# A change to a kernel

A Trainium2 kernel in Tile for eight cores. Each change is traced through the code before it is run; then its result is given, and at the end why.

## The inputs

From the reference program:

~~~python
kernel_name = 'mk_seq_preln_d1_jaxref_r2_0fa339'
~~~

The reference program's inputs, by name, type and shape, before any split over the cores:

~~~text
L0_attn_x: bfloat16 [2, 4096, 512]
L0_attn_ln_gamma: bfloat16 [512]
L0_attn_ln_beta: bfloat16 [512]
L0_attn_W_in: bfloat16 [2048, 512]
L0_attn_conv_w: bfloat16 [1024, 1, 4]
L0_attn_conv_b: bfloat16 [1024]
L0_attn_A_log: bfloat16 [1024, 16]
L0_attn_D_param: bfloat16 [1024]
L0_attn_W_xproj: bfloat16 [33, 1024]
L0_attn_W_dt: bfloat16 [1024, 33]
L0_attn_b_dt: bfloat16 [1024]
L0_attn_W_out: bfloat16 [512, 1024]
L0_ffn_cond: bfloat16 [4, 2048, 256]
L0_ffn_mask: bfloat16 [4, 2048]
L0_ffn_W_shared: bfloat16 [512, 512]
L0_ffn_W_expert: bfloat16 [512, 512]
L0_ffn_W_gate: bfloat16 [512, 7]
L0_ffn_bias: bfloat16 [512]
~~~

## The kernel

This version passes the check below. Parts that the changes do not touch are left out, as marked.

~~~python
from concourse import mybir
import concourse.bass as bass
DT = mybir.dt
ALU = mybir.AluOpType
ACTF = mybir.ActivationFunctionType
AX = mybir.AxisListType
BF = DT.bfloat16
FP = DT.float32
T = 512
NCH = 8
NS = 16
EPS = 1e-5
LIMIT = 9.9
def input_shard_spec():
    return {}
def clamped_layer(tc, ins, out):
    import contextlib
    nc = tc.nc
    V, S, G, PE = nc.vector, nc.scalar, nc.gpsimd, nc.tensor
    x_in = ins["L0_attn_x"]
    xpd = nc.dram_tensor("clamp_xp", [128, 33], FP)
    with contextlib.ExitStack() as es:
        cp = es.enter_context(tc.tile_pool(name="c_const", bufs=1))
        wk = es.enter_context(tc.tile_pool(name="c_wk", bufs=1))
        pm = es.enter_context(tc.psum_pool(name="c_ps", bufs=3))
        def load(shape, src, name):
            t = cp.tile(shape, BF, name=name)
            nc.sync.dma_start(out=t[:], in_=src)
            return t
        def f32(t, shape, name):
            r = cp.tile(shape, FP, name=name)
            V.tensor_copy(out=r[:], in_=t[:])
            return r
        idf = cp.tile([128, 128], FP, name="c_idf")
        G.memset(idf[:], 1.0)
        G.affine_select(out=idf[:], in_=idf[:], pattern=[[-1, 128]], compare_op=ALU.is_equal,
                        fill=0.0, base=0, channel_multiplier=1)
        ident = cp.tile([128, 128], BF, name="c_ident")
        V.tensor_copy(out=ident[:], in_=idf[:])
        mhalf = cp.tile([128, 1], FP, name="c_mhalf")
# ... lines 41 to 49 left out
        fb = load([128, 512], ins["L0_ffn_bias"][:].partition_broadcast(128), "c_fb")
        A = cp.tile([128, 8, NS], FP, name="c_A")
        S.activation(A[:], al[:], ACTF.Exp)
        V.tensor_scalar(out=A[:], in0=A[:], scalar1=-1.0, scalar2=None, op0=ALU.mult)
        iA = cp.tile([128, 8, NS], FP, name="c_iA")
        V.tensor_scalar(out=iA[:], in0=A[:], scalar1=1e-8, scalar2=None, op0=ALU.add)
        V.reciprocal(out=iA[:], in_=iA[:])
        def transposed(nm, src, rows, cols, name):
# ... lines 58 to 60 left out
            nat = wk.tile([p, nr, cols], BF, name=f"{name}_n", tag="c_nat")
            nc.sync.dma_start(out=nat[:], in_=src.rearrange("(j p) k -> p j k", p=p))
            t = cp.tile([pk, nk, rows], BF, name=name)
            for k in range(nk):
                for j in range(nr):
                    tp = pm.tile([pk, p], BF, name="c_tp", tag="c_tp")
# ... lines 67 to 70 left out
        woT = transposed("out", ins["L0_attn_W_out"][:], 512, 1024, "c_woT")
        wsT = transposed("sh", ins["L0_ffn_W_shared"][:], 512, 512, "c_wsT")
# ... lines 73 to 75 left out
        h = cp.tile([128, 8, NS], FP, name="c_h")
        xpre = cp.tile([128, 8, 131], FP, name="c_xpre")
        def rows_of(ps_shape, lhs, rhs, n, name):
            ps = pm.tile(ps_shape, FP, name=name, tag="c_mm")
            for k in range(n):
                PE.matmul(ps[:], lhsT=lhs(k), rhs=rhs(k), start=(k == 0), stop=(k == n - 1))
            return ps
        def norm(src, dst, sc, off):
            bst = wk.tile([128, 6], FP, name="c_bst")
            V.bn_stats(out=bst[:], in_=src[:])
            mv = wk.tile([128, 2], FP, name="c_mv")
            V.bn_aggr(out=mv[:], in_=bst[:])
            rs = wk.tile([128, 1], FP, name="c_rs")
            V.tensor_scalar(out=rs[:], in0=mv[:, 1:2], scalar1=sc, scalar2=off, op0=ALU.mult, op1=ALU.add)
            G.tensor_tensor(out=rs[:], in0=rs[:], in1=mhalf[:], op=ALU.pow)
            V.tensor_scalar(out=dst[:], in0=src[:], scalar1=mv[:, 0:1], scalar2=rs[:, 0:1], op0=ALU.subtract, op1=ALU.mult)
        def tile_of_tokens(bb, t0):
            xt = wk.tile([128, 512], BF, name="c_xt")
            nc.sync.dma_start(out=xt[:], in_=x_in[bb, bass.ds(t0, 128), :])
            xn = wk.tile([128, 512], BF, name="c_xn")
            norm(xt, xn, 1.0 + EPS, EPS * EPS)
            xnT = wk.tile([128, 4, 128], BF, name="c_xnT")
            for k in range(4):
                tp = pm.tile([128, 128], BF, name="c_tp", tag="c_tp")
# ... lines 100 to 102 left out
            zs = wk.tile([128, 8, 128], FP, name="c_zs")
# ... lines 104 to 109 left out
            acc = wk.tile([128, 8, 128], FP, name="c_acc")
# ... lines 111 to 116 left out
            xs = wk.tile([128, 8, 128], BF, name="c_xs")
            S.activation(xs[:], acc[:], ACTF.Silu)
            ps = rows_of([128, 33], lambda k: xs[:, k, :], lambda k: wxT[:, k, :], 8, "c_px")
            xp = wk.tile([128, 33], FP, name="c_xp")
            V.tensor_copy(out=xp[:], in_=ps[:])
            nc.sync.dma_start(out=xpd[:], in_=xp[:])
            bc = wk.tile([128, 128, 33], FP, name="c_bc")
# ... lines 124 to 126 left out
            xpb = wk.tile([33, 128], BF, name="c_xpb")
            V.tensor_copy(out=xpb[:], in_=ps[:])
            dtt = wk.tile([128, 8, 128], FP, name="c_dt")
# ... lines 130 to 133 left out
            y = wk.tile([128, 8, 128], FP, name="c_y")
            W = 16
            for t1 in range(0, 128, W):
                ts = slice(t1, t1 + W)
                a = wk.tile([128, W, 8, NS], FP, name="c_a", bufs=2)
                v = wk.tile([128, W, 8, NS], FP, name="c_v", bufs=2)
                def over(t):
                    return t.unsqueeze(2).to_broadcast([128, W, NS])
                def state(t):
                    return t.unsqueeze(1).to_broadcast([128, W, NS])
# ... lines 144 to 159 left out
            yz = wk.tile([128, 8, 128], BF, name="c_yz")
# ... lines 161 to 165 left out
            x2 = wk.tile([128, 512], FP, name="c_x2")
            V.tensor_tensor(out=x2[:], in0=ps[:], in1=xt[:], op=ALU.add)
            xf = wk.tile([128, 512], BF, name="c_xf")
            norm(x2, xf, 1.0, EPS)
            xfT = wk.tile([128, 4, 128], BF, name="c_xfT")
            for k in range(4):
                tp = pm.tile([128, 128], BF, name="c_tp", tag="c_tp")
# ... lines 173 to 175 left out
            lg = wk.tile([128, 8], FP, name="c_lg")
            V.memset(lg[:], -3.0e38)
            V.tensor_copy(out=lg[:, 0:7], in_=ps[:])
            m8 = wk.tile([128, 8], FP, name="c_m8")
            V.max(out=m8[:], in_=lg[:])
            nm = wk.tile([128, 1], FP, name="c_nm")
            V.tensor_scalar(out=nm[:], in0=m8[:, 0:1], scalar1=-1.0, scalar2=None, op0=ALU.mult)
            e2 = wk.tile([128, 2], FP, name="c_e2")
            S.activation(e2[:], m8[:, 0:2], ACTF.Exp, bias=nm[:])
            den = wk.tile([128, 1], FP, name="c_den")
# ... lines 186 to 188 left out
            ws = wk.tile([128, 1], FP, name="c_ws")
# ... lines 190 to 194 left out
            ot = wk.tile([128, 512], BF, name="c_ot")
# ... lines 196 to 202 left out
def kernel(tc, ins, outs):
    nc = tc.nc
    V, S, G, PE = nc.vector, nc.scalar, nc.gpsimd, nc.tensor
# ... lines 206 to 210 left out
    xgd = [nc.dram_tensor(f"xgd{c}", [8, 128, 512], BF) for c in range(NCH)]
    cd = [nc.dram_tensor(f"cd{c}", [NS, T], BF) for c in range(NCH)]
    og = [nc.dram_tensor(f"og{c}", [8, 128, 512], BF) for c in range(NCH)]
    import contextlib
    fp = tc.tile_pool(name="flag", bufs=1)
    es0 = contextlib.ExitStack()
    flag = es0.enter_context(fp).tile([1, 1], DT.int32, name="flag")
    with contextlib.ExitStack() as es:
        cp = es.enter_context(tc.tile_pool(name="const", bufs=1))
        pers = es.enter_context(tc.tile_pool(name="pers", bufs=1))
        wk = es.enter_context(tc.tile_pool(name="wk", bufs=2))
        sm = es.enter_context(tc.tile_pool(name="sm", bufs=4))
        ap_ = es.enter_context(tc.tile_pool(name="ap", bufs=10))
        gp = es.enter_context(tc.tile_pool(name="gp", bufs=3))
        psw = es.enter_context(tc.psum_pool(name="psw", bufs=3))
        psy = es.enter_context(tc.psum_pool(name="psy", bufs=2))
        psm = es.enter_context(tc.psum_pool(name="psm", bufs=3))
        rvd = [nc.dram_tensor(f"rvd{c}", [128, 8, 256], BF) for c in range(NCH - 1)]
        flags = pers.tile([1, 8, 1], FP, name="flags")
        rlast = pers.tile([128, 8, 256], BF, name="rlast")
        recv = rvd + [rlast]
        xpd = [nc.dram_tensor(f"xpd{c}", [8, 32, T], BF) for c in range(NCH)]
        xpe = [nc.dram_tensor(f"xpe{c}", [8, 1, T], BF) for c in range(NCH)]
        es.enter_context(tc.manual_schedule(engines={mybir.EngineType.PE, mybir.EngineType.Activation,
                                                     mybir.EngineType.DVE, mybir.EngineType.Pool}))
        x0 = [wk.tile([128, 512], BF, name="x0", tag="xt", bufs=4) for j in range(4)]
        win = wk.tile([128, 4, 512], BF, name="win", tag="wnat", bufs=1)
# ... lines 238 to 242 left out
        def load(shape, src, name, eng=None, dt=BF):
            t = cp.tile(shape, dt, name=name)
            (eng or nc.sync).dma_start(out=t[:], in_=src)
            return t
        def own(nm):
            return ins[nm][bass.ds(q * 256, 256)]
        al = load([128, 2, NS], own("L0_attn_A_log").rearrange("(m p) n -> p m n", p=128), "al", nc.scalar)
        xown = [None] * 3
        for c in (1, 2):
            xown[c] = cp.tile([128, 512], BF, name=f"xown{c}")
# ... lines 253 to 257 left out
        wxp = cp.tile([33, 256], BF, name="wxp")
# ... lines 259 to 264 left out
        wout = load([128, 4, 256], ins["L0_attn_W_out"][:, bass.ds(q * 256, 256)].rearrange("(j p) d -> p j d", p=128), "wout")
        wg = load([128, 4, 7], ins["L0_ffn_W_gate"][:].rearrange("(k p) e -> p k e", p=128), "wg")
        fb = load([1, 512], ins["L0_ffn_bias"][:].rearrange("(o f) -> o f", o=1), "fb")
        idf = cp.tile([128, 128], FP, name="idf")
        ident = cp.tile([128, 128], BF, name="ident")
        G.memset(idf[:], 1.0)
        G.affine_select(out=idf[:], in_=idf[:], pattern=[[-1, 128]], compare_op=ALU.is_equal,
                        fill=0.0, base=0, channel_multiplier=1)
        mhalf = cp.tile([128, 4], FP, name="mhalf")
        V.memset(mhalf[:], -0.5)
        lgs = cp.tile([128, 8], FP, name="lgs")
        V.memset(lgs[:], -3.0e38)
        mone = cp.tile([128, 1], FP, name="mone")
        V.memset(mone[:], -1.0)
        ones1 = cp.tile([1, 128], BF, name="ones1")
        V.memset(ones1[:], 1.0)
        dmat = cp.tile([128, 65], BF, name="dmat")
        V.memset(dmat[:], 0.0)
        V.tensor_copy(out=ident[:], in_=idf[:])
# ... lines 284 to 287 left out
        hm = cp.tile([128, 2], FP, name="hm")
        V.tensor_reduce(out=hm[:], in_=idf[:].rearrange("p (h r) -> p h r", h=2), axis=AX.X, op=ALU.add)
        drep = cp.tile([128, 65, NS], BF, name="drep")
        def ln_tiles(xts, res):
            n = len(xts)
            mv = sm.tile([128, 4, 2], FP, name="mv")
            for i, xt in enumerate(xts):
                bst = sm.tile([128, 6], FP, name="bst")
                V.bn_stats(out=bst[:], in_=xt[:])
                V.bn_aggr(out=mv[:, i, :], in_=bst[:])
            vv = sm.tile([128, 4], FP, name="vv")
            V.tensor_scalar(out=vv[:, 0:n], in0=mv[:, 0:n, 1], scalar1=1.0 + EPS, scalar2=EPS * EPS,
                            op0=ALU.mult, op1=ALU.add)
            rs = sm.tile([128, 4], FP, name="rs")
            G.tensor_tensor(out=rs[:, 0:n], in0=vv[:, 0:n], in1=mhalf[:, 0:n], op=ALU.pow)
            yield
            for i, xt in enumerate(xts):
                xn = wk.tile([128, 512], BF, name="xn")
                V.tensor_scalar(out=xn[:], in0=xt[:], scalar1=mv[:, i, 0:1], scalar2=rs[:, i:i + 1],
                                op0=ALU.subtract, op1=ALU.mult)
                tp = psm.tile([128, 4, 128], BF, name="tp", tag="mm")
# ... lines 309 to 312 left out
        def f32(src, shape, name):
            t = cp.tile(shape, FP, name=name)
            V.tensor_copy(out=t[:], in_=src)
            return t
        A = cp.tile([128, 2, NS], FP, name="A")
        iA = cp.tile([128, 2, NS], FP, name="iA")
        Am = cp.tile([128, 2, NS], FP, name="Am")
        xm = pers.tile([128, NCH, 4], FP, name="xm")
        bTs = [pers.tile([128, 4, NS], BF, name=f"bT{c}") for c in range(NCH)]
        iAb = cp.tile([128, 2, NS], BF, name="iAb")
        iAr = cp.tile([128, 2, NS], FP, name="iAr")
        wt = cp.tile([128, 4, 4, 128], BF, name="wt")
        biasx = cp.tile([128, 4], FP, name="biasx")
        cdg = cp.tile([128, 2, 4, 128], BF, name="cdg")
        idg = cp.tile([128, 2, NS, 128], BF, name="idg")
        wxT = cp.tile([128, 2, 33], BF, name="wxT")
        sel = cp.tile([128, 32], BF, name="sel")
        selF = cp.tile([128, 32], FP, name="selF")
        wdBC = cp.tile([128, 2, 128], BF, name="wdBC")
        wd0 = cp.tile([4, 2, 128], BF, name="wd0")
        iAT = cp.tile([NS, 2, 128], BF, name="iAT")
        def prep_in():
            bps = psy.tile([128, 4], FP, name="bps", tag="yp0", bufs=1)
            for k in range(4):
                tp = psm.tile([128, 4, 128], BF, name="tp", tag="mm")
                for m in range(4):
                    PE.transpose(out=tp[:, m, :], in_=win[:, m, k * 128:(k + 1) * 128], identity=ident[:])
                wraw = wk.tile([128, 4, 128], BF, name="wraw", tag="ot", bufs=2)
# ... lines 341 to 347 left out
        def prep_conv():
            for m in range(2):
                for k in range(4):
                    V.tensor_scalar(out=cdg[:, m, k, :], in0=ident[:], scalar1=cwf[:, m, k:k + 1], scalar2=None, op0=ALU.mult)
            tp = psm.tile([128, 2, 34], BF, name="tpx", tag="mm")
            for m in range(2):
                PE.transpose(out=tp[:, m, 0:33], in_=wxp[:, m * 128:(m + 1) * 128], identity=ident[0:33, 0:33])
            V.tensor_copy(out=wxT[:], in_=tp[:, :, 0:33])
        def prep_A():
            S.activation(A[:], al[:], ACTF.Exp)
            V.tensor_scalar(out=A[:], in0=A[:], scalar1=-1.0, scalar2=None, op0=ALU.mult)
            V.tensor_scalar(out=iA[:], in0=A[:], scalar1=1e-8, scalar2=None, op0=ALU.add)
            V.reciprocal(out=iA[:], in_=iA[:])
            V.tensor_scalar(out=Am[:], in0=A[:], scalar1=0.001, scalar2=None, op0=ALU.mult)
            V.tensor_copy(out=iAb[:], in_=iA[:])
            V.tensor_copy(out=iAr[:], in_=iAb[:])
        def prep_x():
            V.tensor_reduce(out=selF[:], in_=idf[:].rearrange("p (r n) -> p n r", n=32), axis=AX.X, op=ALU.add)
            V.tensor_copy(out=sel[:], in_=selF[:])
            rp = wk.tile([128, 2, 132], BF, name="rep", bufs=1)
# ... lines 368 to 371 left out
            for wid, src, dst in ((128, lambda m: rp[:, m, 0:128], wdBC), (4, lambda m: rp[:, m, 128:132], wd0),
                                  (NS, lambda m: iAb[:, m, :], iAT)):
                tp = psm.tile([wid, 2, 128], BF, name="tpw", tag="mm")
# ... lines 375 to 377 left out
        woT = cp.tile([128, 2, 512], BF, name="woT")
        wsT = cp.tile([128, 4, 512], BF, name="wsT")
        weT = cp.tile([128, 4, 512], BF, name="weT")
        carry = [cp.tile([128, NS], BF, name=f"carry{m}") for m in range(2)]
        def late_weights():
            for m in range(2):
                for n in range(NS):
                    G.tensor_scalar(out=idg[:, m, n, :], in0=ident[:], scalar1=iAr[:, m, n:n + 1], scalar2=None, op0=ALU.mult)
        def ffn_weights():
            yield 0
            for i, (nm, dst) in enumerate((("L0_ffn_W_shared", wsT), ("L0_ffn_W_expert", weT))):
                src = wk.tile([128, 4, 512], BF, name="wffn", tag="wnat", bufs=1)
                nc.sync.dma_start(out=src[:], in_=ins[nm][:].rearrange("(j p) k -> p j k", p=128))
                yield 32 + i * 9
                for k in range(4):
                    tp = psm.tile([128, 4, 128], BF, name="tp", tag="mm")
                    for j in range(4):
                        PE.transpose(out=tp[:, j, :], in_=src[:, j, k * 128:(k + 1) * 128], identity=ident[:])
                    yield 33 + i * 9 + k
                    S.copy(dst[:, k, :], tp[:].rearrange("p a b -> p (a b)"))
            for m in range(2):
                tp = psm.tile([128, 4, 128], BF, name="tp", tag="mm")
                for j in range(4):
                    PE.transpose(out=tp[:, j, :], in_=wout[:, j, m * 128:(m + 1) * 128], identity=ident[:])
                yield 45 + m
                S.copy(woT[:, m, :], tp[:].rearrange("p a b -> p (a b)"))
        cc = es.enter_context(tc.collective(
            replica_groups=[list(range(8))],
            shared_outs=[t[:] for t in recv + xgd[1:] + xpd + xpe + og + [flags]], sems=4 * NCH + 1))
        sems = cc.sems
        st = [dict() for _ in range(NCH)]
        hold = [False]
        def fe0(c):
# ... lines 411 to 413 left out
            else:
                xt = wk.tile([128, 512], BF, name="xt", tag="xt", bufs=4)
                nc.sync.dma_start(out=xt[:], in_=x_in[bass.ds(b, 1), bass.ds(q * 128 + c * T, 128), :].rearrange("o p f -> (o p) f"))
            yield 4
            mv = sm.tile([128, 2], FP, name="mv1")
            bst = sm.tile([128, 6], FP, name="bst")
# ... lines 420 to 423 left out
            vv = sm.tile([128, 1], FP, name="vv1")
            V.tensor_scalar(out=vv[:], in0=mv[:, 1:2], scalar1=1.0 + EPS, scalar2=EPS * EPS, op0=ALU.mult, op1=ALU.add)
            rs = sm.tile([128, 1], FP, name="rs1")
            G.tensor_tensor(out=rs[:], in0=vv[:], in1=mhalf[:, 0:1], op=ALU.pow)
            yield 12
            xn = wk.tile([128, 512], BF, name="xn")
            V.tensor_scalar(out=xn[:], in0=xt[:], scalar1=mv[:, 0:1], scalar2=rs[:, 0:1], op0=ALU.subtract, op1=ALU.mult)
            yield 13
            tp = psm.tile([128, 4, 128], BF, name="tp", tag="mm")
# ... lines 433 to 435 left out
            snd = wk.tile([128, 512], BF, name="xsnd", bufs=1)
# ... lines 437 to 440 left out
            xnT = wk.tile([128, 4, 4, 128], BF, name="xnT", bufs=2)
# ... lines 442 to 444 left out
        def in_proj_x(c, f=None):
# ... lines 446 to 448 left out
            xpre = wk.tile([128, 2, T + 3], BF, name="xpre", bufs=2)
# ... lines 450 to 454 left out
            for m in range(2):
                ps = psm.tile([128, T], FP, name="ps_in", tag="mm")
# ... lines 457 to 464 left out
        def pre_x(c, fn=ACTF.Identity):
            d = st[c]
            yield 6
            xs = wk.tile([128, 2, T], BF, name="xs", bufs=3)
            d["xs"] = xs
            for m in range(2):
                ps = psm.tile([128, T], FP, name="ps_cv", tag="mm")
                for k in range(4):
                    PE.matmul(ps[:], lhsT=cdg[:, m, k, :], rhs=d["xpre"][:, m, k:k + T], start=(k == 0), stop=(k == 3))
                    if k == 1:
                        yield 2 * m + 7
                yield 2 * m + 8
                S.activation(xs[:, m, :], ps[:], fn, bias=cbf[:, m:m + 1])
        def pre_z(c, fn=ACTF.Identity):
            d = st[c]
            yield 10
            zs = wk.tile([128, 2, T], BF, name="zs", bufs=4)
            d["zs"] = zs
            for m in range(2):
                ps = psm.tile([128, T], FP, name="ps_z", tag="mm")
                for k in range(4):
                    PE.matmul(ps[:], lhsT=wt[:, k, 2 + m, :], rhs=d["xnT"][:, :, k, :], start=(k == 0), stop=(k == 3))
                    if k == 1:
                        yield 2 * m + 11
                yield 2 * m + 12
                S.activation(zs[:, m, :], ps[:], fn, bias=biasx[:, 2 + m:3 + m])
        def pre_dt(c, fn=ACTF.Identity):
            d = st[c]
            yield 14
            dtt = wk.tile([128, 2, T], FP, name="dtt")
            d["dt"] = dtt
            g, gD = d["g"]
            for m in range(2):
                ps = psm.tile([128, T], FP, name="ps_dt", tag="mm")
                PE.matmul(ps[:], lhsT=wdBC[:, m, :], rhs=g[:], start=True, stop=False)
                PE.matmul(ps[:], lhsT=wd0[:, m, :], rhs=gD[:], start=False, stop=True)
                yield 15 + m
                S.activation(dtt[:, m, :], ps[:], fn, bias=bdtf[:, m:m + 1])
        def act_group(cx, cz, cd_):
            yield 19
            if cx is not None:
                xs = st[cx]["xs"]
                S.activation(xs[:], xs[:], ACTF.Silu)
            for z in cz:
                zs = st[z]["zs"]
                S.activation(zs[:], zs[:], ACTF.Silu)
            hold[0] = True
            yield 21
            xp = xproj(cx) if cx is not None else None
            if xp is not None:
                next(xp)
                next(xp)
                next(xp)
            if cd_ is not None:
                dtt = st[cd_]["dt"]
                S.activation(dtt[:], dtt[:], ACTF.Softplus)
                st[cd_]["dtok"] = True
            hold[0] = False
            yield 25
            if xp is not None:
                run(xp)
        def silu_x(c):
            yield 5
            xs = st[c]["xs"]
            S.activation(xs[:], xs[:], ACTF.Silu)
        def xproj(c):
            d = st[c]
            yield 23
            xs = d["xs"]
            ps = psm.tile([33, T], FP, name="ps_xp", tag="mm")
            for m in range(2):
                PE.matmul(ps[:], lhsT=wxT[:, m, :], rhs=xs[:, m, :], start=(m == 0), stop=(m == 1))
            yield 24
            xpb = wk.tile([33, T], BF, name="xpb", bufs=1)
            S.copy(xpb[:], ps[:])
            sem = sems[4 * c + 1]
            n = cc.remote_dma_broadcast_einops(xpd[c][:], xpb[0:32, :], remote_sem=sem, repeat="R p f -> S R p f")
            n += cc.remote_dma_broadcast_einops(xpe[c][:], xpb[32:33, :], remote_sem=sem, repeat="R p f -> S R p f")
            yield 28
            cc.wait_inc(sem, n, acquire=[xpd[c][:], xpe[c][:]])
            g = wk.tile([128, T], BF, name="g")
            gd = wk.tile([4, T], BF, name="gd")
            d["g"] = [g, gd]
            nc.sync.dma_start(out=g[:], in_=xpd[c][bass.ds(b * 4, 4)].rearrange("r n t -> (r n) t"))
            nc.sync.dma_start(out=gd[:], in_=xpe[c][bass.ds(b * 4, 4)].rearrange("r n t -> (r n) t"))
        def x_tr(c):
            d = st[c]
            yield 1
            xs = d["xs"]
            tp = psm.tile([128, 4, 2, 128], BF, name="tp_xT", tag="mm")
            for i in range(4):
                for m in range(2):
                    PE.transpose(out=tp[:, i, m, :], in_=xs[:, m, i * 128:(i + 1) * 128], identity=ident[:])
            yield 2
            xT = wk.tile([128, 2, 4, 2, 128], BF, name="xT", bufs=3)
            S.activation(xT[:, 0], tp[:], ACTF.Copy, scale=hm[:, 0:1])
            if c == 0:
                V.tensor_scalar(out=xT[:, 1], in0=tp[:], scalar1=hm[:, 1:2], scalar2=None, op0=ALU.mult)
            else:
                S.activation(xT[:, 1], tp[:], ACTF.Copy, scale=hm[:, 1:2])
            d["xT"] = xT
            for i in range(4):
                yield 10 + i
                mj = wk.tile([128, 2, 2, 128], BF, name="mj", tag="jk", bufs=1)
                V.tensor_scalar(out=mj[:], in0=xT[:, :, i], scalar1=0.2785, scalar2=None, op0=ALU.max, op1=ALU.max,
                                accum_out=xm[:, c, i:i + 1])
        def fe2(c):
            d = st[c]
            yield 0
            g, gD = d["g"]
            psc = psm.tile([NS, T], FP, name="ps_c", tag="mm")
            PE.matmul(psc[:], lhsT=sel[:, 16:32], rhs=g[:], start=True, stop=True)
            psb = psm.tile([128, 4, NS], FP, name="ps_bt", tag="mm")
            for i in range(4):
                PE.matmul(psb[:, i, :], lhsT=g[:, i * 128:(i + 1) * 128], rhs=sel[:, 0:16], start=True, stop=True,
                          skip_group_check=True)
            yield 1
            crow = wk.tile([NS, T], BF, name="crow", bufs=1)
            S.copy(crow[:], psc[:])
            nc.sync.dma_start(out=cd[c][:], in_=crow[:])
            d["crow"] = crow
            bT = bTs[c]
            S.copy(bT[:], psb[:])
            yield 3
            bl = wk.tile([128, NS], BF, name="bl", bufs=3)
            V.tensor_tensor(out=bl[:], in0=drep[:, 64, :], in1=bT[:, 3, :], op=ALU.mult)
            d["bl"] = bl
            bd = wk.tile([128, 4, 65, NS], BF, name="bd")
            d["bd"] = bd
            for i in range(4):
                V.tensor_tensor(out=bd[:, i], in0=drep[:], in1=bT[:, i, :].unsqueeze(1).to_broadcast([128, 65, NS]), op=ALU.mult)
                yield 4 + i
        def fe3(c):
            d = st[c]
            yield 19
            g = d["g"][0]
            psb2 = psm.tile([NS, T], FP, name="ps_b", tag="mm")
            PE.matmul(psb2[:], lhsT=sel[:, 0:16], rhs=g[:], start=True, stop=True)
            yield 22
            crow = d["crow"]
            cbp = wk.tile([NS, T], BF, name="cbp", bufs=1)
            V.tensor_tensor(out=cbp[:], in0=psb2[:], in1=crow[:], op=ALU.mult)
            xg = wk.tile([128, 2, T], BF, name="xg", bufs=3)
            d["xg"] = xg
            yield 23
            for m in range(2):
                ps = psm.tile([128, T], FP, name="ps_g", tag="mm")
                PE.matmul(ps[:], lhsT=iAT[:, m, :], rhs=cbp[:], start=True, stop=True)
                yield 25 + 2 * m
                V.scalar_tensor_tensor(out=xg[:, m, :], in0=ps[:], scalar=dpf[:, m:m + 1], in1=d["xs"][:, m, :],
                                       op0=ALU.add, op1=ALU.mult)
        def load_cbc(c, ng):
            t = wk.tile([128, 4, T], BF, name="cbc", bufs=3)
            nc.sync.dma_start(out=t[:].rearrange("p n t -> p (n t)"),
                              in_=cd[c][ng * 4:ng * 4 + 4, :].rearrange("n t -> (n t)").partition_broadcast(128))
            st[c].setdefault("cbc", {})[ng] = t
        SL = [(c, ng, m, k) for c in range(NCH) for ng in range(4) for m in range(2) for k in range(4)]
        NSL = len(SL)
        LA, LW, LAG = 9, 2, 9
        at, wps, gts, cgs = {}, {}, {}, {}
        def emit_a(s):
            c, ng, m, k = SL[s]
            n = ng * 4 + k
            a = ap_.tile([128, T], FP, name="a")
            S.activation(a[:], st[c]["dt"][:, m, :], ACTF.Exp, scale=A[:, m, n:n + 1], bias=Am[:, m, n:n + 1])
            at[s] = a
        def emit_w(s):
# ... lines 632 to 634 left out
            wp = psw.tile([128, T], FP, name="wp")
# ... lines 636 to 645 left out
        def emit_scan(s):
# ... lines 647 to 649 left out
            if k == 0:
                gts[g] = gp.tile([128, 4, T], BF, name="gt")
# ... lines 652 to 654 left out
            if k % 2:
                if k == 1:
                    cgs[g] = gp.tile([128, 4, T], BF, name="cg", bufs=3)
# ... lines 658 to 660 left out
                E = V if c == NCH - 1 and ng == 3 and m == 1 else G
                E.tensor_tensor(out=cgs[g][:, ks, :], in0=gt[:, ks, :], in1=st[c]["cbc"][ng][:, ks, :], op=ALU.mult)
        def emit_y(s):
# ... lines 664 to 666 left out
            if n == 0:
                d[("yp", m)] = psy.tile([128, T], FP, name=f"yp{m}", bufs=1)
                if m == 0:
                    d["yz"] = wk.tile([128, 2, T], BF, name="yz")
# ... lines 671 to 674 left out
                def fin():
                    V.tensor_tensor(out=d["yz"][:, m, :], in0=yp[:], in1=d["zs"][:, m, :], op=ALU.mult)
                later.append([2, fin])
        later = []
        def run_later(all_=False):
            for e in list(later):
                e[0] -= 1
                if e[0] < 0 or all_:
                    later.remove(e)
                    e[1]()
        def be(c):
# ... lines 686 to 688 left out
            xr = wk.tile([128, 512], BF, name="xr", bufs=2)
            for h in range(2):
                nc.sync.dma_start(out=xr[h * 64:(h + 1) * 64, :], in_=x_in[h, bass.ds(pid * 64 + c * T, 64), :])
            yield 15
            snd = wk.tile([128, 8, 4, 64], BF, name="snd", tag="wnat", bufs=1)
            for j in range(4):
                ps = psm.tile([128, T], FP, name="ps_o", tag="mm")
                for m in range(2):
                    PE.matmul(ps[:], lhsT=woT[:, m, j * 128:(j + 1) * 128], rhs=d["yz"][:, m, :], start=(m == 0), stop=(m == 1))
                (V.tensor_copy if last and j % 2 else S.copy)(snd[:, :, j, :], ps[:].rearrange("p (s t) -> p s t", s=8))
                yield 16 + j
            n = cc.remote_dma_broadcast_einops(recv[c][:], snd[:].rearrange("p s j t -> p s (j t)"), remote_sem=sems[4 * c + 2],
                                               rearrange="R p S f -> S p R f")
            yield 27
# ... lines 703 to 705 left out
            else:
                rt = wk.tile([128, 8, 256], BF, name="rt", bufs=1)
                nc.sync.dma_start(out=rt[:], in_=recv[c][:])
            yield 30
            rv = rt[:].rearrange("p r (j t) -> p r j t", j=4)
            ps = psm.tile([128, 512], FP, name="ps_x2", tag="mm")
            PE.matmul(ps[:], lhsT=ident[:], rhs=xr[:], start=True, stop=False, skip_group_check=True)
            for h in range(2):
                for r in range(4):
                    for j in range(4):
                        PE.matmul(ps[h * 64:(h + 1) * 64, j * 128:(j + 1) * 128], lhsT=rv[:, h * 4 + r, j, :], rhs=ident[:],
                                  start=False, stop=(h == 1 and r == 3 and j == 3), skip_group_check=True)
                    if r % 2:
                        yield 30 + 2 * h + (r + 1) // 2
            x2 = wk.tile([128, 512], FP, name="x2", bufs=1)
            SE = V if fast else G
            nmu = sm.tile([128, 1], FP, name="nmu")
            rs = sm.tile([128, 1], FP, name="rs2")
            vv = sm.tile([128, 1], FP, name="vv2")
            xf = wk.tile([128, 512], BF, name="xf", bufs=1)
            if fast:
                bst = sm.tile([128, 6], FP, name="bst")
                mv = sm.tile([128, 2], FP, name="mv1")
# ... lines 729 to 734 left out
            else:
                s1 = sm.tile([128, 1], FP, name="s1")
                S.activation(x2[:], ps[:], ACTF.Identity, accum_out=s1[:])
                yield 36 if fast else 36
                G.tensor_scalar(out=nmu[:], in0=s1[:], scalar1=-1.0 / 512, scalar2=None, op0=ALU.mult)
                yield 36 if fast else 38
                jk = wk.tile([128, 512], BF, name="jk", bufs=1)
                s2 = sm.tile([128, 1], FP, name="s2")
                S.activation(jk[:], x2[:], ACTF.Square, bias=nmu[:], accum_out=s2[:])
                yield 36 if fast else 40
                G.tensor_scalar(out=vv[:], in0=s2[:], scalar1=1.0 / 512, scalar2=EPS, op0=ALU.mult, op1=ALU.add)
                G.tensor_tensor(out=rs[:], in0=vv[:], in1=mhalf[:, 0:1], op=ALU.pow)
                G.tensor_scalar(out=xf[:], in0=x2[:], scalar1=nmu[:, 0:1], scalar2=rs[:, 0:1], op0=ALU.add, op1=ALU.mult)
            yield 36 if fast else 43
            tp = psm.tile([128, 4, 128], BF, name="tp", tag="mm")
            for k in range(4):
                PE.transpose(out=tp[:, k, :], in_=xf[:, k * 128:(k + 1) * 128], identity=ident[:])
            yield 37 if fast else 44
            xfT = wk.tile([128, 4, 128], BF, name="xfT", bufs=1)
            S.copy(xfT[:], tp[:])
            yield 38 if fast else 45
            pg = psm.tile([128, 7], FP, name="ps_gate", tag="mm")
            for k in range(4):
                PE.matmul(pg[:], lhsT=xfT[:, k, :], rhs=wg[:, k, :], start=(k == 0), stop=(k == 3))
            yield 39 if fast else 46
            lg = lgs
            S.copy(lg[:, 0:7], pg[:])
            p1 = psm.tile([128, 512], FP, name="ps_sh", tag="mm")
            for k in range(4):
                PE.matmul(p1[:], lhsT=xfT[:, k, :], rhs=wsT[:, k, :], start=(k == 0), stop=False)
                if k == 1:
                    yield 40 if fast else 47
            PE.matmul(p1[:], lhsT=ones1[:], rhs=fb[:], start=False, stop=True)
            if not fast:
                yield 48
            m8 = sm.tile([128, 8], FP, name="m8")
            V.max(out=m8[:], in_=lg[:])
            nm = sm.tile([128, 1], FP, name="nm")
            SE.tensor_scalar(out=nm[:], in0=m8[:, 0:1], scalar1=-1.0, scalar2=None, op0=ALU.mult)
            yield 41 if fast else 50
            e2 = sm.tile([128, 2], FP, name="e2")
            S.activation(e2[:], m8[:, 0:2], ACTF.Exp, bias=nm[:])
            sh = wk.tile([128, 512], FP, name="sh", bufs=1)
            S.copy(sh[:], p1[:])
            p2 = psm.tile([128, 512], FP, name="ps_ex", tag="mm")
            for k in range(4):
                PE.matmul(p2[:], lhsT=xfT[:, k, :], rhs=weT[:, k, :], start=(k == 0), stop=(k == 3))
                if k == 1:
                    yield 42 if fast else 51
            yield 43 if fast else 53
            den = sm.tile([128, 1], FP, name="den")
# ... lines 786 to 790 left out
            ew = sm.tile([128, 2], FP, name="ew")
            SE.tensor_scalar(out=ew[:], in0=e2[:], scalar1=den[:, 0:1], scalar2=None, op0=ALU.mult)
            wsum = sm.tile([128, 1], FP, name="wsum")
            SE.tensor_tensor(out=wsum[:], in0=ew[:, 0:1], in1=ew[:, 1:2], op=ALU.add)
            SE.tensor_tensor(out=sh[:], in0=sh[:], in1=x2[:], op=ALU.add)
            yield 44 if fast else 57
            ot = wk.tile([128, 512], BF, name="ot")
            V.scalar_tensor_tensor(out=ot[:], in0=p2[:], scalar=wsum[:, 0:1], in1=sh[:], op0=ALU.mult, op1=ALU.add)
            n = cc.remote_dma_broadcast_einops(og[c][:], ot[:], remote_sem=sems[4 * c + 3], repeat="R p f -> S R p f")
            yield 48 if fast else 62
# ... lines 801 to 804 left out
        def run(g):
            for _ in g:
                pass
        xnT0 = wk.tile([128, 4, 4, 128], BF, name="xnT", bufs=2)
# ... lines 809 to 835 left out
        V.tensor_copy(out=drep[:], in_=dmat[:].unsqueeze(2).to_broadcast([128, 65, NS]))
# ... lines 837 to 864 left out
        def step(s):
            for e in list(streams):
                while e[0] <= s:
                    try:
                        e[0] = e[2] + next(e[1])
                    except StopIteration:
                        streams.remove(e)
                        break
        def start(g, base):
            streams.append([base + next(g), g, base])
        def bound():
            yield 2
            tp = psm.tile([NS, 2, 128], FP, name="ps_ia", tag="mm")
# ... lines 878 to 880 left out
            im = sm.tile([NS, 1], FP, name="im")
            V.tensor_reduce(out=im[:], in_=tp[:].rearrange("p a b -> p (a b)"), axis=AX.X, op=ALU.min)
            dg = sm.tile([NS, NS], FP, name="dg")
            V.tensor_scalar(out=dg[:], in0=idf[0:NS, 0:NS], scalar1=im[:, 0:1], scalar2=-1.0, op0=ALU.mult, op1=ALU.mult)
            o16 = sm.tile([NS, 128], FP, name="o16", bufs=1)
            V.memset(o16[:], 1.0)
            yield 4
            pr = psm.tile([128, NS], FP, name="ps_ir", tag="mm")
            PE.matmul(pr[:], lhsT=o16[:], rhs=dg[:], start=True, stop=True)
            yield 5
            ir = sm.tile([128, NS], FP, name="ir", bufs=1)
            V.tensor_copy(out=ir[:], in_=pr[:])
            bm = sm.tile([128, NCH, 4], FP, name="bm", bufs=1)
            ba = sm.tile([128, 4, NS], FP, name="ba", bufs=2)
            for c in range(NCH):
                G.tensor_tensor(out=ba[:], in0=bTs[c][:], in1=ir[:].unsqueeze(1).to_broadcast([128, 4, NS]), op=ALU.mult)
                V.tensor_reduce(out=bm[:, c, :], in_=ba[:], axis=AX.X, op=ALU.max, apply_absolute_value=True)
                yield 6 + c
            V.tensor_tensor(out=bm[:], in0=bm[:], in1=xm[:], op=ALU.mult)
            mx = sm.tile([128, 1], FP, name="mx")
            V.tensor_reduce(out=mx[:], in_=bm[:].rearrange("p a b -> p (a b)"), axis=AX.X, op=ALU.max)
            yield 15
            tq = psm.tile([1, 128], FP, name="ps_mx", tag="mm")
            PE.transpose(out=tq[:], in_=mx[:], identity=idf[:])
            yield 16
            m1 = sm.tile([1, 1], FP, name="m1")
            V.tensor_reduce(out=m1[:], in_=tq[:], axis=AX.X, op=ALU.max)
            n = cc.remote_dma_broadcast_einops(flags[:], m1[:], remote_sem=sems[4 * NCH], repeat="R p f -> S p R f")
            yield 22
            cc.wait_inc(sems[4 * NCH], n, acquire=[flags[:]])
            V.tensor_reduce(out=m1[:], in_=flags[:].rearrange("p r f -> p (r f)"), axis=AX.X, op=ALU.max)
            V.tensor_scalar(out=flag[:], in0=m1[:], scalar1=LIMIT, scalar2=None, op0=ALU.is_gt)
        next_a = next_w = 0
        for c in range(NCH):
            B = c * 32
            o = [0] * 10
            if c == 0:
                streams.append([0, ip1, 0])
                start(fe3(0), -18)
                start(pre_x(1), -6)
                start(silu_x(1), 0)
                start(xproj(1), -14)
                start(pre_z(1), 2)
                o = [16, 9, 2, 2, 6, 4, 2, 3, 2, 6]
            if c + 1 < NCH:
                start(fe2(c + 1), B + o[0])
                start(x_tr(c + 1), B + o[1])
# ... lines 928 to 973 left out
~~~

## The check

Each version is built for the chip and then run in the instruction-level simulator with its race detector on. The run must end, and the outputs must be finite and agree with the reference within bounds. A version can fail by a data race, a semaphore race, a deadlock, NaN or inf, wrong values, a read of memory that it has not written, or a refusal by the build. The simulator fills memory that was never written with NaN and refuses most reads of bytes that still belong to an earlier tile. Tile gives a tile its slot at its first write; tiles of one tag take their slots in the order in which the code first writes them, while other ready work may be reordered; a deadlock over slots is found when the kernel is built.

## Change 1, to the kernel above

~~~diff
--- before.py
+++ after.py
@@ -318,7 +318,7 @@
         iA = cp.tile([128, 2, NS], FP, name="iA")
         Am = cp.tile([128, 2, NS], FP, name="Am")
         xm = pers.tile([128, NCH, 4], FP, name="xm")
-        bTs = [pers.tile([128, 4, NS], BF, name=f"bT{c}") for c in range(NCH)]
+        bTs = pers.tile([128, 4 * NCH, NS], BF, name="bTs")
         iAb = cp.tile([128, 2, NS], BF, name="iAb")
         iAr = cp.tile([128, 2, NS], FP, name="iAr")
         wt = cp.tile([128, 4, 4, 128], BF, name="wt")
@@ -384,7 +384,13 @@
                 for n in range(NS):
                     G.tensor_scalar(out=idg[:, m, n, :], in0=ident[:], scalar1=iAr[:, m, n:n + 1], scalar2=None, op0=ALU.mult)
         def ffn_weights():
-            yield 0
+            yield 28
+            for m in range(2):
+                tp = psm.tile([128, 4, 128], BF, name="tp", tag="mm")
+                for j in range(4):
+                    PE.transpose(out=tp[:, j, :], in_=wout[:, j, m * 128:(m + 1) * 128], identity=ident[:])
+                yield 29 + m
+                S.copy(woT[:, m, :], tp[:].rearrange("p a b -> p (a b)"))
             for i, (nm, dst) in enumerate((("L0_ffn_W_shared", wsT), ("L0_ffn_W_expert", weT))):
                 src = wk.tile([128, 4, 512], BF, name="wffn", tag="wnat", bufs=1)
                 nc.sync.dma_start(out=src[:], in_=ins[nm][:].rearrange("(j p) k -> p j k", p=128))
@@ -395,12 +401,6 @@
                         PE.transpose(out=tp[:, j, :], in_=src[:, j, k * 128:(k + 1) * 128], identity=ident[:])
                     yield 33 + i * 9 + k
                     S.copy(dst[:, k, :], tp[:].rearrange("p a b -> p (a b)"))
-            for m in range(2):
-                tp = psm.tile([128, 4, 128], BF, name="tp", tag="mm")
-                for j in range(4):
-                    PE.transpose(out=tp[:, j, :], in_=wout[:, j, m * 128:(m + 1) * 128], identity=ident[:])
-                yield 45 + m
-                S.copy(woT[:, m, :], tp[:].rearrange("p a b -> p (a b)"))
         cc = es.enter_context(tc.collective(
             replica_groups=[list(range(8))],
             shared_outs=[t[:] for t in recv + xgd[1:] + xpd + xpe + og + [flags]], sems=4 * NCH + 1))
@@ -464,7 +464,7 @@
                 S.activation(xpre[:, m, 3:T + 3], ps[:], ACTF.Identity, bias=biasx[:, m:m + 1])
         def pre_x(c, fn=ACTF.Identity):
             d = st[c]
-            yield 6
+            yield 7
             xs = wk.tile([128, 2, T], BF, name="xs", bufs=3)
             d["xs"] = xs
             for m in range(2):
@@ -472,12 +472,12 @@
                 for k in range(4):
                     PE.matmul(ps[:], lhsT=cdg[:, m, k, :], rhs=d["xpre"][:, m, k:k + T], start=(k == 0), stop=(k == 3))
                     if k == 1:
-                        yield 2 * m + 7
-                yield 2 * m + 8
+                        yield 2 * m + 8
+                yield 2 * m + 9
                 S.activation(xs[:, m, :], ps[:], fn, bias=cbf[:, m:m + 1])
         def pre_z(c, fn=ACTF.Identity):
             d = st[c]
-            yield 10
+            yield 15
             zs = wk.tile([128, 2, T], BF, name="zs", bufs=4)
             d["zs"] = zs
             for m in range(2):
@@ -485,12 +485,12 @@
                 for k in range(4):
                     PE.matmul(ps[:], lhsT=wt[:, k, 2 + m, :], rhs=d["xnT"][:, :, k, :], start=(k == 0), stop=(k == 3))
                     if k == 1:
-                        yield 2 * m + 11
-                yield 2 * m + 12
+                        yield 2 * m + 16
+                yield 2 * m + 17
                 S.activation(zs[:, m, :], ps[:], fn, bias=biasx[:, 2 + m:3 + m])
         def pre_dt(c, fn=ACTF.Identity):
             d = st[c]
-            yield 14
+            yield 19
             dtt = wk.tile([128, 2, T], FP, name="dtt")
             d["dt"] = dtt
             g, gD = d["g"]
@@ -498,7 +498,7 @@
                 ps = psm.tile([128, T], FP, name="ps_dt", tag="mm")
                 PE.matmul(ps[:], lhsT=wdBC[:, m, :], rhs=g[:], start=True, stop=False)
                 PE.matmul(ps[:], lhsT=wd0[:, m, :], rhs=gD[:], start=False, stop=True)
-                yield 15 + m
+                yield 20 + m
                 S.activation(dtt[:, m, :], ps[:], fn, bias=bdtf[:, m:m + 1])
         def act_group(cx, cz, cd_):
             yield 19
@@ -564,7 +564,7 @@
                 S.activation(xT[:, 1], tp[:], ACTF.Copy, scale=hm[:, 1:2])
             d["xT"] = xT
             for i in range(4):
-                yield 10 + i
+                yield 4 + i
                 mj = wk.tile([128, 2, 2, 128], BF, name="mj", tag="jk", bufs=1)
                 V.tensor_scalar(out=mj[:], in0=xT[:, :, i], scalar1=0.2785, scalar2=None, op0=ALU.max, op1=ALU.max,
                                 accum_out=xm[:, c, i:i + 1])
@@ -583,8 +583,8 @@
             S.copy(crow[:], psc[:])
             nc.sync.dma_start(out=cd[c][:], in_=crow[:])
             d["crow"] = crow
-            bT = bTs[c]
-            S.copy(bT[:], psb[:])
+            bT = bTs[:, 4 * c:4 * c + 4, :]
+            S.copy(bT, psb[:])
             yield 3
             bl = wk.tile([128, NS], BF, name="bl", bufs=3)
             V.tensor_tensor(out=bl[:], in0=drep[:, 64, :], in1=bT[:, 3, :], op=ALU.mult)
@@ -689,24 +689,24 @@
             xr = wk.tile([128, 512], BF, name="xr", bufs=2)
             for h in range(2):
                 nc.sync.dma_start(out=xr[h * 64:(h + 1) * 64, :], in_=x_in[h, bass.ds(pid * 64 + c * T, 64), :])
-            yield 15
+            yield 12
             snd = wk.tile([128, 8, 4, 64], BF, name="snd", tag="wnat", bufs=1)
             for j in range(4):
                 ps = psm.tile([128, T], FP, name="ps_o", tag="mm")
                 for m in range(2):
                     PE.matmul(ps[:], lhsT=woT[:, m, j * 128:(j + 1) * 128], rhs=d["yz"][:, m, :], start=(m == 0), stop=(m == 1))
+                yield 13 + j
                 (V.tensor_copy if last and j % 2 else S.copy)(snd[:, :, j, :], ps[:].rearrange("p (s t) -> p s t", s=8))
-                yield 16 + j
             n = cc.remote_dma_broadcast_einops(recv[c][:], snd[:].rearrange("p s j t -> p s (j t)"), remote_sem=sems[4 * c + 2],
                                                rearrange="R p S f -> S p R f")
-            yield 27
+            yield 25
             cc.wait_inc(sems[4 * c + 2], n, acquire=[recv[c][:]])
             if last:
                 rt = rlast
             else:
                 rt = wk.tile([128, 8, 256], BF, name="rt", bufs=1)
                 nc.sync.dma_start(out=rt[:], in_=recv[c][:])
-            yield 30
+            yield 28
             rv = rt[:].rearrange("p r (j t) -> p r j t", j=4)
             ps = psm.tile([128, 512], FP, name="ps_x2", tag="mm")
             PE.matmul(ps[:], lhsT=ident[:], rhs=xr[:], start=True, stop=False, skip_group_check=True)
@@ -716,13 +716,14 @@
                         PE.matmul(ps[h * 64:(h + 1) * 64, j * 128:(j + 1) * 128], lhsT=rv[:, h * 4 + r, j, :], rhs=ident[:],
                                   start=False, stop=(h == 1 and r == 3 and j == 3), skip_group_check=True)
                     if r % 2:
-                        yield 30 + 2 * h + (r + 1) // 2
+                        yield 28 + 2 * h + (r + 1) // 2
             x2 = wk.tile([128, 512], FP, name="x2", bufs=1)
             SE = V if fast else G
             nmu = sm.tile([128, 1], FP, name="nmu")
             rs = sm.tile([128, 1], FP, name="rs2")
             vv = sm.tile([128, 1], FP, name="vv2")
             xf = wk.tile([128, 512], BF, name="xf", bufs=1)
+            yield 33
             if fast:
                 bst = sm.tile([128, 6], FP, name="bst")
                 mv = sm.tile([128, 2], FP, name="mv1")
@@ -735,53 +736,62 @@
             else:
                 s1 = sm.tile([128, 1], FP, name="s1")
                 S.activation(x2[:], ps[:], ACTF.Identity, accum_out=s1[:])
-                yield 36 if fast else 36
+                yield 35
                 G.tensor_scalar(out=nmu[:], in0=s1[:], scalar1=-1.0 / 512, scalar2=None, op0=ALU.mult)
-                yield 36 if fast else 38
+                yield 37
                 jk = wk.tile([128, 512], BF, name="jk", bufs=1)
                 s2 = sm.tile([128, 1], FP, name="s2")
                 S.activation(jk[:], x2[:], ACTF.Square, bias=nmu[:], accum_out=s2[:])
-                yield 36 if fast else 40
+                yield 39
                 G.tensor_scalar(out=vv[:], in0=s2[:], scalar1=1.0 / 512, scalar2=EPS, op0=ALU.mult, op1=ALU.add)
                 G.tensor_tensor(out=rs[:], in0=vv[:], in1=mhalf[:, 0:1], op=ALU.pow)
                 G.tensor_scalar(out=xf[:], in0=x2[:], scalar1=nmu[:, 0:1], scalar2=rs[:, 0:1], op0=ALU.add, op1=ALU.mult)
-            yield 36 if fast else 43
+            yield 33 if fast else 42
             tp = psm.tile([128, 4, 128], BF, name="tp", tag="mm")
             for k in range(4):
                 PE.transpose(out=tp[:, k, :], in_=xf[:, k * 128:(k + 1) * 128], identity=ident[:])
-            yield 37 if fast else 44
+            yield 34 if fast else 44
             xfT = wk.tile([128, 4, 128], BF, name="xfT", bufs=1)
             S.copy(xfT[:], tp[:])
-            yield 38 if fast else 45
+            yield 35 if fast else 45
             pg = psm.tile([128, 7], FP, name="ps_gate", tag="mm")
             for k in range(4):
                 PE.matmul(pg[:], lhsT=xfT[:, k, :], rhs=wg[:, k, :], start=(k == 0), stop=(k == 3))
-            yield 39 if fast else 46
+            yield 36 if fast else 46
             lg = lgs
             S.copy(lg[:, 0:7], pg[:])
-            p1 = psm.tile([128, 512], FP, name="ps_sh", tag="mm")
-            for k in range(4):
-                PE.matmul(p1[:], lhsT=xfT[:, k, :], rhs=wsT[:, k, :], start=(k == 0), stop=False)
-                if k == 1:
-                    yield 40 if fast else 47
-            PE.matmul(p1[:], lhsT=ones1[:], rhs=fb[:], start=False, stop=True)
-            if not fast:
+            def shared():
+                p1 = psm.tile([128, 512], FP, name="ps_sh", tag="mm")
+                for k in range(4):
+                    PE.matmul(p1[:], lhsT=xfT[:, k, :], rhs=wsT[:, k, :], start=(k == 0), stop=False)
+                    if k == 1:
+                        yield 37 if fast else 55
+                PE.matmul(p1[:], lhsT=ones1[:], rhs=fb[:], start=False, stop=True)
+                d["p1"] = p1
+            if fast:
+                yield from shared()
+            else:
                 yield 48
             m8 = sm.tile([128, 8], FP, name="m8")
             V.max(out=m8[:], in_=lg[:])
             nm = sm.tile([128, 1], FP, name="nm")
             SE.tensor_scalar(out=nm[:], in0=m8[:, 0:1], scalar1=-1.0, scalar2=None, op0=ALU.mult)
-            yield 41 if fast else 50
+            yield 38 if fast else 50
             e2 = sm.tile([128, 2], FP, name="e2")
             S.activation(e2[:], m8[:, 0:2], ACTF.Exp, bias=nm[:])
+            if not fast:
+                yield 54
+                yield from shared()
+                yield 56
             sh = wk.tile([128, 512], FP, name="sh", bufs=1)
-            S.copy(sh[:], p1[:])
+            S.copy(sh[:], d["p1"][:])
+            yield 38 if fast else 57
             p2 = psm.tile([128, 512], FP, name="ps_ex", tag="mm")
             for k in range(4):
                 PE.matmul(p2[:], lhsT=xfT[:, k, :], rhs=weT[:, k, :], start=(k == 0), stop=(k == 3))
                 if k == 1:
-                    yield 42 if fast else 51
-            yield 43 if fast else 53
+                    yield 39 if fast else 58
+            yield 40 if fast else 59
             den = sm.tile([128, 1], FP, name="den")
             SE.tensor_tensor(out=den[:], in0=e2[:, 0:1], in1=e2[:, 1:2], op=ALU.add)
             if fast:
@@ -793,11 +803,11 @@
             wsum = sm.tile([128, 1], FP, name="wsum")
             SE.tensor_tensor(out=wsum[:], in0=ew[:, 0:1], in1=ew[:, 1:2], op=ALU.add)
             SE.tensor_tensor(out=sh[:], in0=sh[:], in1=x2[:], op=ALU.add)
-            yield 44 if fast else 57
+            yield 41 if fast else 62
             ot = wk.tile([128, 512], BF, name="ot")
             V.scalar_tensor_tensor(out=ot[:], in0=p2[:], scalar=wsum[:, 0:1], in1=sh[:], op0=ALU.mult, op1=ALU.add)
             n = cc.remote_dma_broadcast_einops(og[c][:], ot[:], remote_sem=sems[4 * c + 3], repeat="R p f -> S R p f")
-            yield 48 if fast else 62
+            yield 47 if fast else 69
             cc.wait_inc(sems[4 * c + 3], n, acquire=[og[c][:]])
             for h in range(2):
                 nc.sync.dma_start(out=out[h, c * T:(c + 1) * T, :].rearrange("(r p) f -> r p f", r=8),
@@ -891,11 +901,10 @@
             ir = sm.tile([128, NS], FP, name="ir", bufs=1)
             V.tensor_copy(out=ir[:], in_=pr[:])
             bm = sm.tile([128, NCH, 4], FP, name="bm", bufs=1)
-            ba = sm.tile([128, 4, NS], FP, name="ba", bufs=2)
-            for c in range(NCH):
-                G.tensor_tensor(out=ba[:], in0=bTs[c][:], in1=ir[:].unsqueeze(1).to_broadcast([128, 4, NS]), op=ALU.mult)
-                V.tensor_reduce(out=bm[:, c, :], in_=ba[:], axis=AX.X, op=ALU.max, apply_absolute_value=True)
-                yield 6 + c
+            ba = wk.tile([128, NCH * 4, NS], BF, name="ba", tag="jk", bufs=1)
+            G.tensor_tensor(out=ba[:], in0=bTs[:], in1=ir[:].unsqueeze(1).to_broadcast([128, NCH * 4, NS]), op=ALU.mult)
+            yield 10
+            V.tensor_reduce(out=bm[:].rearrange("p a b -> p (a b)"), in_=ba[:], axis=AX.X, op=ALU.max, apply_absolute_value=True)
             V.tensor_tensor(out=bm[:], in0=bm[:], in1=xm[:], op=ALU.mult)
             mx = sm.tile([128, 1], FP, name="mx")
             V.tensor_reduce(out=mx[:], in_=bm[:].rearrange("p a b -> p (a b)"), axis=AX.X, op=ALU.max)
@@ -913,15 +922,15 @@
         next_a = next_w = 0
         for c in range(NCH):
             B = c * 32
-            o = [0] * 10
+            o = [6] + [0] * 9
             if c == 0:
                 streams.append([0, ip1, 0])
                 start(fe3(0), -18)
-                start(pre_x(1), -6)
+                start(pre_x(1), -7)
                 start(silu_x(1), 0)
                 start(xproj(1), -14)
-                start(pre_z(1), 2)
-                o = [16, 9, 2, 2, 6, 4, 2, 3, 2, 6]
+                start(pre_z(1), -3)
+                o = [16, 9, 2, 1, 1, -1, 2, 3, 2, 6]
             if c + 1 < NCH:
                 start(fe2(c + 1), B + o[0])
                 start(x_tr(c + 1), B + o[1])
~~~

### Trace

1. Hunks in order.
- `bTs` becomes one `pers` tile, [128, 32, 16] BF. It is 1024 bytes per partition, as the eight 128-byte tiles were.
- `ffn_weights`: first yield 28 instead of 0; the `woT` transposes move first (29, 30). Tags `mm` and `wnat`.
- `pre_x` +1, `pre_z` +5, `pre_dt` +5 steps.
- `x_tr`: the four `mj` writes (tag `jk`, bufs 1) move from 10..13 to 4..7.
- `fe2`: `bT` is a slice of `bTs`.
- `be`: new yields; `snd` copies one step after their matmuls; `shared()` holds `p1`, later on the slow path; `d["p1"]` is new.
- `bound`: `ba` becomes one BF [128, 32, 16] tile of `wk` with tag `jk`; one multiply and one reduce.
- Start offsets: `o[0]` is 6 for c ≥ 1; the c = 0 offsets change.

2. Shapes and names of `bTs`. `bT = bTs[:, 4 * c:4 * c + 4, :]` covers rows 0..3 for c = 0, 12..15 for c = 3, 28..31 for c = 7. `S.copy(bT, psb[:])` has [128, 4, 16] on both sides. `bT[:, 3, :]` and `bT[:, i, :].unsqueeze(1)` slice that view. The slices are disjoint and cover all 32 rows. In `bound`, `ir[:].unsqueeze(1).to_broadcast([128, 32, 16])` matches `bTs[:]`. The reduce takes [128, 32, 16] to 32 columns of `bm`, and row 4c+i lands at `bm[:, c, i]`, the index that `xm[:, c, i]` has.

3. Operands and precision of `ba`. Pool reads `bTs` and `ir`, both SBUF, and writes SBUF; no PSUM operand reaches GpSimd. The reduction is a max into FP `bm`, not a sum, so BF input accumulates nothing. Rounding moves the bound by at most about 0.4 percent before `scalar1=LIMIT`. `ba` holds 32·16·2 = 1024 bytes, as `mj` (2·2·128·2) and `jk` (512·2) do, so the slot does not grow.

4. Can `woT` or the weights be late? `ffn_weights` now yields 28, 29, 30 (woT copies at 29 and 30), 32, 33..36, 41, 42..45. The old woT copies came at 45 and 46 and fed `be(0)` at its yield 15, which fits a `be` base of 32 (47). The exact start is in left-out lines. With that base the new woT read is at 32+12 = 44, after 30. `wsT` is done at 36 and `weT` at 45; the slow path reads them at 32+54 and 32+57.

5. Tag `wnat`, one slot: does `snd` come between reads of `wffn`? The expert `wffn` is read by transposes at 41..44 (k = 3 is emitted after yield 44). `snd` is first written after yield 13, step 45. The old first write was at 47. One step of room remains, and the last transposes wait only for `mm` slots freed by copies already emitted at 44. No later access of the old tile stands behind the new tile's first write.

6. Is `yz` ready for `be` at 12? The last y of a chunk is emitted at about offset 31+9 = 40, i.e. 8 in the next chunk. `later.append([2, fin])` fires on the third `run_later`, at offset 10 or 11 by where the left-out main loop calls it. The read is at 12, so it follows either way.

7. Do `pre_z` and `pre_dt` now collide with `act_group`? With offset 0, `pre_z` m = 0 copies at 17 and m = 1 at 19; `act_group` runs `Silu` at 19. `pre_dt` copies at 20 and 21; `Softplus` runs at 21. Both are ties if the bases agree. `step` walks `for e in list(streams)`, and `start` appends, so the earlier started stream goes first. The deltas of `o[3]`, `o[4]`, `o[5]` at c = 0 are -1, -5, -5, exactly the shifts of `pre_x`, `pre_z`, `pre_dt`, while `o[6]` and up are unchanged. This suggests those three are started before `act_group`, which puts the copy ahead at a tie. The start lines are left out, so this stays a risk without a printed close. At c = 0 the absolute steps of the three are unchanged.

8. `mm` slots (3) over a middle chunk, with `be(c-1)` at base B and `be(c-2)` 32 earlier. Offsets: x2 28..33 (0..1 of the next), x_tr 1..2, fe2 two tiles 6..7, pre_x 7..9 and 9..11, tp 10..12, ps_o 12..16 one at a time, pg 13..14, pre_z 15..17 and 17..19, ps_b 19..22, pre_dt 19..20 and 20..21, xp at 21, p1 22..24, ps_g 23..25 and 25..27, p2 25..30. At 6..7 two are open; at 7 pre_x adds a third at most; at 19 pre_z m = 1, ps_b and pre_dt make three; at 21 ps_b, dt and xp make three. Tiles of left-out `fe0` and `in_proj_x` add at unknown offsets. A fully written tile can still be drained by Activation while PE stalls, so a fourth tile is not by itself a cycle.

9. `be` buffers with bufs 1: `x2` written 33, last read after 59, next write 65. `sh` written 56, last read 62. `xfT` 44..58, next 76. `rt` 25..32, next 57. None overlaps. For `shared()`, `d["p1"] = p1` precedes `S.copy(sh[:], d["p1"][:])` on both paths: `yield from` finishes first. `d` already serves `d["yz"]`.

10. Tag `jk`, one slot: `mj` at offsets 4..7 of a chunk interleaves with the `Square` of `be(c-2)` at 37-32 = 5. Each of these tiles has one access, so its release never waits for later code. VectorE may stall for Activation's `Square`, which needs `nmu` from Pool, emitted at offset 3. That chain points backwards only.

11. `ba` differs: written after `bound`'s yield 5, read after 10. A `mj` in between would wait on VectorE for a reduce behind it on the same engine: a cycle. The last `mj` belong to `x_tr(7)`, chunk 6 offsets 4..7. If `bound` starts in chunk 7, step 224, only `be(5)`'s `Square` (192+37 = 229) can meet it. If it is second, Activation waits for the reduce at 234. VectorE's scans up to there need `a` tiles emitted about 9 steps ahead and `wp` 2 ahead, so nothing closes a cycle.

12. Is all of `bTs` written before the one multiply? `fe2(7)` copies at chunk 6 offset 6+1 = 7, step 199. The old loop read row group 7 only at its yield 12; now it is read at 5. A base of 195 or more orders it; a base at the very start of chunk 6 would read unwritten rows and also meet step 11's cycle. The start of `bound` is left out. The old loop read `xm` at base+13, and `xm` of c = 7 was written at 192+13, so old base 192 was only a tie; a start in chunk 7 fits the empty front end there.

13. Weighing. No printed line shows a fault. The riskiest new access is the single read of `bTs[:]` into the shared `jk` slot; `yield 10` with the `mj` writes moved to 4..7 keeps it clear for any start after chunk 6's first steps. Next come the ties of step 7. If it fails, a deadlock or an unwritten read is likeliest; the forecast is a pass.

Verdict before the run: it passes the check (chance of passing: 71 in 100).

### Result

The version passed the check.

## Why change 1 passed

A near version read memory that it had not written, or went out of bounds:

~~~text
concourse.bass_interp.WorkerFailure: Worker process crashed during simulation: 1 (exit code 1), 3 (exit code 1), 4 (exit code 1), 5 (exit code 1), 6 (exit code 1), 7 (exit code 1), 8 (exit code 1)
Worker 1 raised RuntimeError: Attempt to read data for sbuf tensor woT_215 (id: 54) accessed memory that's uninitialized
(The other workers' errors are in this exception's `raised`, and on stderr.)
~~~

From that version to this one:

~~~diff
--- before.py
+++ after.py
@@ -385,5 +385,11 @@
                     G.tensor_scalar(out=idg[:, m, n, :], in0=ident[:], scalar1=iAr[:, m, n:n + 1], scalar2=None, op0=ALU.mult)
         def ffn_weights():
-            yield 0
+            yield 28
+            for m in range(2):
+                tp = psm.tile([128, 4, 128], BF, name="tp", tag="mm")
+                for j in range(4):
+                    PE.transpose(out=tp[:, j, :], in_=wout[:, j, m * 128:(m + 1) * 128], identity=ident[:])
+                yield 29 + m
+                S.copy(woT[:, m, :], tp[:].rearrange("p a b -> p (a b)"))
             for i, (nm, dst) in enumerate((("L0_ffn_W_shared", wsT), ("L0_ffn_W_expert", weT))):
                 src = wk.tile([128, 4, 512], BF, name="wffn", tag="wnat", bufs=1)
@@ -396,10 +402,4 @@
                     yield 33 + i * 9 + k
                     S.copy(dst[:, k, :], tp[:].rearrange("p a b -> p (a b)"))
-            for m in range(2):
-                tp = psm.tile([128, 4, 128], BF, name="tp", tag="mm")
-                for j in range(4):
-                    PE.transpose(out=tp[:, j, :], in_=wout[:, j, m * 128:(m + 1) * 128], identity=ident[:])
-                yield 45 + m
-                S.copy(woT[:, m, :], tp[:].rearrange("p a b -> p (a b)"))
         cc = es.enter_context(tc.collective(
             replica_groups=[list(range(8))],
~~~

The easiest break is `woT`. Change 1 moves the first read in `be`, `lhsT=woT[:, m, j * 128:(j + 1) * 128]`, from `yield 15` to `yield 12`. Tile builds dependencies from the order in which the code emits accesses, so a read emitted before the first write waits for nothing.

The start lines of `be` and `ffn_weights` are left out. A base of 32 for `be(0)` and of 0 for `ffn_weights` is likely: the old read then came at 47, after the copies following `yield 45 + m` (45 and 46), and the new one comes at 44.

The near version keeps `yield 0` and those late copies. The read at 44 therefore precedes both writes of `woT`, and the message names it: "sbuf tensor woT_215 ... accessed memory that's uninitialized". It names no instruction; the `ps_o` matmul is the only printed reader.

The two hunks that separate the versions cure it. The transposes move ahead of the `wffn` loop, with `yield 28` and `yield 29 + m`, so `S.copy(woT[:, m, :], ...)` is emitted at 29 and 30. A read at 44 then waits for both.

The old order was protected only by the later `yield 15`. The deciding rule, that memory must be written before it is read, comes from the message and the stated check.

On a chip. No chip run of this version is shown, and a pass in the simulator leaves that open.

The trace in hindsight. Step 4 decided it: it set the new read at 44 against copies at 29 and 30, and gave the old copies as 45 and 46, though it did not say that 44 falls before them.

One slip: step 9, "`rt` 25..32". The last `rv` matmuls (h = 1, r = 2 and 3) are emitted after the yield of 31, so the range is 25..31; its finding stands.

Step 13 called the `bTs[:]` read the riskiest, while the near run broke on `woT`.

Steps 4 and 5 rest on the unseen starts of `be` and `ffn_weights`, steps 6 and 8 on unseen callers, steps 7, 11 and 12 on unseen starts. The pass settles the ties of step 7, the slots of step 8 and the order in steps 11 and 12 for the simulator.

To carry over. When a generator-scheduled consumer is moved earlier, compare its new absolute step with the steps of all the writes that fill each operand, above all weights prepared late by another generator.
